# A change to a kernel

A Trainium2 kernel in raw Bass. Each change is traced through the code before it is run; then its result is given, and at the end why.

## The inputs

From the reference program:

~~~python
kernel_name = 'mk_seq_postln_d1_jaxref_r8_45a0e1'
~~~

The reference program's inputs, by name, type and shape:

~~~text
L0_attn_x: float32 [2, 1024, 128]
L0_attn_w_qkv: float32 [128, 384]
L0_attn_q_scale: float32 [8]
L0_attn_k_scale: float32 [8]
L0_attn_w_proj: float32 [128, 128]
L0_attn_b_proj: float32 [128]
L0_ffn_w1_w: float32 [512, 128]
L0_ffn_w1_s: float32 [512]
L0_ffn_w2_w: float32 [512, 128]
L0_ffn_w2_s: float32 [512]
L0_ffn_h1_w: float32 [512, 512]
L0_ffn_h1_s: float32 [512]
L0_ffn_h2_w: float32 [512, 512]
L0_ffn_h2_s: float32 [512]
L0_ffn_w3_w: float32 [128, 512]
L0_ffn_w3_s: float32 [128]
~~~

## The kernel

This version passes the check below. Parts that the changes do not touch are left out, as marked.

~~~python
from contextlib import ExitStack
import numpy as np
import concourse.bass as bass
from concourse import mybir
F32 = mybir.dt.float32
F32R = mybir.dt.float32r
BF16 = mybir.dt.bfloat16
I32 = mybir.dt.int32
ALU = mybir.AluOpType
ACT = mybir.ActivationFunctionType
AX = mybir.AxisListType
P = 128
BATCH, SEQ, DIM = 2, 1024, 128
HEADS, HD = 16, 8
TOK = BATCH * SEQ
HID = 512
CH = 512
NCH = TOK // CH
TILES = CH // P
HG = 4
NG = HEADS // HG
KT = SEQ // P
STEPS = NG * KT
BLOCKS = CH // 32
PARTS = 2
QROWS = PARTS * PARTS * HD
MPARTS = 3
HM = HID // P
VW = HD + 1
EPS_RMS, EPS_LN = 1e-6, 1e-5
LOGIT_BOUND = 60.0
MIX_FIRST = 19
MIX_CHUNK = 20
CHAIN_CHUNK = 29
C_S1, C_S2, C_H1, C_H2, C_W3 = 0, 4, 8, 12, 16
C_Q, C_QS, C_K, C_KS = 17, 18, 19, 20
C_QLOW, C_KLOW = 21, 22
NCOL = 23
C_S2H = NCOL
STORED = 16 * PARTS
LOADED = 16 * 3
ROWS_ONLY = 16 * 2
SHIFTED = 16 * HG
WARM = 8
KEEP_WARM = (5, 6, 2, 10, 2, 3)
WARM_STEPS = {28: 7}
ZERO_ROWS = 2
UP_SLOTS = (14, 16, 18, 20, 22, 24, 27, 28)
GATE_STEPS = (8, 10, 12, 15)
GATE_SLOTS = (21, 26, 32, 32)
HIDDEN_SLOTS = ((33, 36, 40, 42), (44, 48, 51, 52))
GELU_STEPS = (20, 26)
GELU_TILES = (((0,), (1,), (2,), (3,)), ((0, 1), (2, 3)))
ACTS = HM + len(GELU_TILES[0]) + len(GELU_TILES[1])
HELD_STEPS = (2, 14, 18, 19, 20, 22, 25, 29)
SPLIT_SLOTS = ((42, 42, 42, 43), (52, 52, 54, 55))
X_SLOT, DOWN_SLOT, Y_SLOT = 12, 56, 59
PROJ_SLOT = 5
Q, K, QS, KS, V = range(5)
W_AT = {K: 0, KS: P, Q: 2 * P, QS: 3 * P, V: 4 * P}
DIRECT = {0: 2, 2: 3, 4: 4, 8: 6, 12: 7}
LATE = ((1, Q), (2, K), (2, Q), (3, K), (3, Q))
TASKS = (("v", 1), ("proj", 0), ("swap", 0), ("var", 0),
# ... lines 64 to 67 left out
TASK_SLOTS = (5, 10, 18, 22, 23, 26, 30, 31, 34, 38, 40, 42, 46, 48, 50, 54, 56, 59, 62)
V_PAIR = 7
SQUARE_PAIRS = (11, 23, 31, 43, 51)
RINV_PAIRS = (22, 30, 38, 49, 57)
def tiles_in_turn(swaps):
    order, found = [0, 1, 2], []
    for u in range(2 * STEPS):
        if u in swaps:
            order[0], order[1] = order[1], order[0]
        found.append(order.pop(0))
        order.append(found[-1])
    assert found[-3:] == [0, 1, 2]
    return found
TILE_SWAPS = (43, 54)
TILE_OF = tiles_in_turn(TILE_SWAPS)
def gelu_count(layer, i):
    return HM + sum(len(GELU_TILES[n]) for n in range(layer)) + i + 1
def wait(eng, sem, count):
    if isinstance(count, int) and count <= 0:
        return
    eng.wait_ge(sem, count)
def build(nc, x_t, x_n, w_qkv, cols, scale_rows, bias, w_proj, w1, w2, h1, h2, w3, tables, means, eye, out):
    ctx = ExitStack()
    with ctx:
        def sb(name, shape, dt):
            return ctx.enter_context(nc.sbuf_tensor(name, shape, dt))
        def sem(name):
            return ctx.enter_context(nc.semaphore(name))
        q_scr = nc.dram_tensor("q_scr", [HEADS * QROWS, TOK], F32).ap()
        k_scr = nc.dram_tensor("k_scr", [HEADS * QROWS, TOK], F32).ap()
        m_scr = nc.dram_tensor("m_scr", [MPARTS, HEADS, TOK], BF16).ap()
# ... lines 99 to 101 left out
        col = sb("col", [P, NCOL + HM], F32)
# ... lines 103 to 106 left out
        x1, yo = (rope[:, i * CH:(i + 1) * CH].rearrange("p (t c) -> p t c", t=TILES) for i in (2, 3))
# ... lines 108 to 134 left out
        NW = 2 * HID + 2 * HM * HID + HM * P
        W1, W2, H1, H2, W3 = 0, HID, 2 * HID, 2 * HID + HM * HID, 2 * HID + 2 * HM * HID
        STAGE = HM * HID
# ... lines 138 to 140 left out
        act_o = ffn[:, 2 * HM * CH:3 * HM * CH]
        w_hi = sb("w_hi", [P, NW], F32R)
        w_lo = sb("w_lo", [P, NW], F32R)
        x_hi = sb("x_hi", [P, CH], F32R)
        x_lo = sb("x_lo", [P, CH], F32R)
        g_hi = sb("g_hi", [P, HM, CH], F32R)
        g_lo = sb("g_lo", [P, HM, CH], F32R)
# ... lines 148 to 154 left out
        MT = HG * TILES
# ... lines 156 to 160 left out
        ps = ctx.enter_context(nc.psum_tensor("ps", [P, 8, CH], F32))
        O_BANK, MIX_BANK = 6, 7
# ... lines 163 to 218 left out
        last_given = sem("last_given")
# ... lines 220 to 223 left out
        last_up = sem("last_up")
        last_read = sem("last_read")
        last_high = sem("last_high")
        last_high_act = sem("last_high_from_scalar")
        last_x_high = sem("last_x_high")
        last_hidden = sem("last_hidden")
        last_act = sem("last_act")
        last_split = sem("last_split")
# ... lines 232 to 239 left out
        max_chain = sem("max_chain")
        block = ctx.enter_context(nc.Block())
        R_PROJ, R_X, R_DOWN, R_Y = 0, 2, 4, 5
        G_ATTN, G_X, G_SPLIT, G_Y = 0, 2, 4, 6
        HT = TILES // 2
        HC = CH // 2
        def parts_of(t, at):
            return parts[:, t % 2].rearrange("p a (i q) -> p i a q", i=2)[:, at]
        def strips(scr, g):
            return scr.rearrange("(j r) t -> j r t", j=HG)[:, bass.ds(HD * PARTS * PARTS * g, HD * PARTS * PARTS)]
        def s_tile(u):
            return ps[:, 2 * TILE_OF[u]:2 * TILE_OF[u] + 2, :]
        @block.sync
        def _(sp):
            def load_x(t):
                sp.dma_start(xT[:, t * CH:(t + 1) * CH], x_t[:, t * CH:(t + 1) * CH]).then_inc(in_x[t], 16)
            def load_tables(n, t0, t1):
                sp.dma_start(rope_t[:, :, t0:t1], tables.rearrange("p (a t) -> p a t", a=2)[:, :, t0:t1]).then_inc(in_rope[n], 16)
            sp.dma_start(wq[:, 0:2 * P], w_qkv[:, 0:2 * P]).then_inc(in_wk, 16)
            load_tables(0, 0, HC)
            sp.dma_start(wq[:, 2 * P:4 * P], w_qkv[:, 2 * P:4 * P]).then_inc(in_wq, 16)
            load_tables(1, HC, CH)
            load_x(1)
            sp.dma_start(wq[:, 4 * P:5 * P], w_qkv[:, 4 * P:5 * P]).then_inc(in_wv, 16)
            load_tables(2, CH, SEQ)
# ... lines 265 to 270 left out
            def stored_rows(k_tiles, q_tiles):
                for t in k_tiles:
                    sp.wait_ge(k_out[t], STORED)
                for t in q_tiles:
                    sp.wait_ge(q_out[t], STORED)
            def load_rows(dst, scr, g, t0, count, signal):
                sp.dma_start(dst.bitcast(F32), strips(scr, g)[:, :, bass.ds(t0, count)]).then_inc(signal, 16)
            def load_group(c, g, shifted=False, values=True, free=True):
                slot = g % 2
                if free:
# ... lines 281 to 291 left out
            def maxima(n, c, g):
                sp.wait_ge(max_split, n + 1)
                load_rows(ka[:, 0], k_scr, g, c // 2 * SEQ, SEQ, max_in)
                load_rows(qa[:, 0], q_scr, g, c * CH, CH, max_in)
                sp.wait_ge(max_rows, n + 1)
                for i in range(MPARTS):
                    sp.dma_start(m_scr[i, bass.ds(HG * g, HG), bass.ds(c * CH, CH)],
                                 max_row[i * MT:(i + 1) * MT, :]).then_inc(max_stored, 16)
# ... lines 300 to 342 left out
        def _(pool):
            pool.dma_start(col[:, 0:NCOL], cols).then_inc(in_cols, 16)
            pool.dma_start(srow[:], scale_rows).then_inc(in_scales, 16)
            pool.memset(v_all[:], 1.0).then_inc(v_ones, 1)
            pool.memset(ones_k[:], 1.0).then_inc(ones_set, 1)
            pool.memset(mhalf[:], -0.5).then_inc(half_set, 1)
            pool.wait_ge(half_set, 1)
            def stage(dst, src, blocks, signal):
                pool.dma_start(dst.rearrange("p (k o) -> p k o", k=blocks), src.rearrange("(k p) o -> p k o", p=P)).then_inc(signal, 16)
            def store(n, t, at):
                rows = (k_scr, q_scr)[at][:, t * CH:(t + 1) * CH].rearrange("(r b a) t -> r b a t", b=PARTS, a=PARTS)
                for i in range(PARTS):
                    pool.wait_ge(parts_done, PARTS * n + i + 1)
                    pool.dma_start((rows[:, i, :, :], rows[:, :, i, :])[at],
                                 parts_of(t, at)[:, i:i + 1, :].bitcast(F32).to_broadcast([P, PARTS, CH])).then_inc((k_out, q_out)[at][t], 16)
            pool.wait_ge(qk_proj, 4)
            stage(h1_raw, h1, HM, in_h1)
            store(0, 0, 0)
            store(1, 0, 1)
            store(2, 1, 0)
            stage(h2_raw, h2, HM, in_h2)
            pool.wait_ge(h1_taken, 1)
            stage(w_raw[:, W1:W1 + HID], w1, 1, in_w123)
            stage(w_raw[:, W2:W2 + HID], w2, 1, in_w123)
            stage(w_raw[:, 2 * HID:2 * HID + HM * P], w3, HM, in_w123)
            store(3, 1, 1)
            store(4, 2, 0)
            store(5, 2, 1)
            store(6, 3, 0)
            store(7, 3, 1)
            def rsqrt(n):
                pool.wait_ge(var1, n + 1)
                pool.tensor_tensor(rs[:], ve[:], mhalf[:], ALU.pow).then_inc(rstd, 1)
            def finish(c):
                rsqrt(2 * c)
                rsqrt(2 * c + 1)
                pool.wait_ge(y_ready, c + 1)
                pool.dma_start(out.rearrange("(t p) c -> p t c", p=P)[:, bass.ds(c * TILES, TILES), :], yo).then_inc(stored, 16)
                pool.wait_ge(stored, 16 * (c + 1))
                pool.nop().then_inc(yo_free, 1)
            pool.nop().then_inc(yo_free, 1)
            with pool.Fori(0, NCH - 1) as c:
                finish(c)
            for n in range(4):
                tiles = slice((n % 2) * HT, (n % 2 + 1) * HT)
                pool.wait_ge(last_var, n + 1)
                pool.tensor_tensor(rs[:, tiles], ve[:, tiles], mhalf[:, tiles], ALU.pow).then_inc(last_rstd, 1)
        @block.tensor
        def _(pe):
            def proj(i, bank, t):
                return pe.matmul(bank, wq[:, W_AT[i]:W_AT[i] + P], xT[:, t * CH:(t + 1) * CH], start=True, stop=True)
            def proj_half(i, bank, hf):
                return pe.matmul(bank, wq[:, W_AT[i]:W_AT[i] + P], xT[:, hf * HC:(hf + 1) * HC], start=True, stop=True)
            def project_v(bank, t):
                for i in range(TILES):
                    mm = pe.matmul(bank[:, i * P:(i + 1) * P], xT[:, t * CH + i * P:t * CH + (i + 1) * P], wq[:, W_AT[V]:W_AT[V] + P],
                                   start=True, stop=True)
                return mm
            def variance(bank, squares):
                return pe.matmul(bank, mean8[:], squares, start=True, stop=True)
# ... lines 403 to 427 left out
            def values(c, step):
                g, kt = divmod(step, KT)
                pe.wait_ge(exp_done, 64 * c + 2 * step + 2)
                if kt == 0:
                    wait(pe, o_copied, 4 * c + g)
                for h in range(HG):
                    v = v_all[:, 0, g, kt, h, :] if isinstance(c, int) and c == 0 and g < 2 else va[:, g % 2, kt, h, :]
                    mm = pe.matmul(ps[32 * h:32 * h + VW, O_BANK, :], v, probs[:, step % 4, h, :],
                                   start=(kt == 0), stop=(kt == KT - 1))
                mm.then_inc(pv_done, 1)
            use = [0]
            def mix(base):
                n = use[0]
                use[0] += 1
                wait(pe, mix_free, base + n)
                return ps[:, MIX_BANK, :]
            def project(base, c):
                bank = mix(base)
                pe.wait_ge(attn_turned, c + 1)
                for i in range(TILES):
                    mm = pe.matmul(bank[:, i * P:(i + 1) * P], attnT[:, i * P:(i + 1) * P], wp[:], start=True, stop=True)
                mm.then_inc(mix_ready, 1)
            def x_transpose(base, c):
                bank = mix(base)
                pe.wait_ge(x1_ready, c + 1)
                for i in range(TILES):
                    mm = pe.transpose(bank[:, i * P:(i + 1) * P], x1[:, i, :], ident[:])
                mm.then_inc(mix_ready, 1)
            def w_at(col0):
                return w_hi[:, col0:col0 + P], w_lo[:, col0:col0 + P]
            def up(base, c, i, passes):
                m, w = i // 2, (W1, W2)[i % 2]
                bank = mix(base)
                pe.wait_ge(xs_ready, c + 1)
                todo = [(a, x) for a in w_at(w + m * P)[:1 + (passes > 2)] for x in (x_hi[:], x_lo[:])]
                for j, (a, x) in enumerate(todo):
                    mm = pe.matmul(bank, a, x, start=(j == 0), stop=(j == len(todo) - 1))
                mm.then_inc(mix_ready, 1)
            def from_tiles(bank, c, layer, w_of, first, passes):
                for k in range(HM):
                    if first:
                        pe.wait_ge(g_ready, 12 * c + HM * layer + k + 1)
                    todo = [(w, x) for w in w_at(w_of(k))[:1 + (passes > 2)] for x in (g_hi[:, k, :], g_lo[:, k, :])]
                    for i, (w, x) in enumerate(todo):
                        mm = pe.matmul(bank, w, x, start=(k == 0 and i == 0), stop=(k == HM - 1 and i == len(todo) - 1))
                mm.then_inc(mix_ready, 1)
            def hidden(base, c, layer, m, passes):
                from_tiles(mix(base), c, layer, lambda k: (H1, H2)[layer] + k * HID + m * P, m == 0, passes)
            def down(base, c, passes):
                from_tiles(mix(base), c, 2, lambda k: W3 + k * P, True, passes)
            def y_transpose(base, c):
                bank = mix(base)
                pe.wait_ge(yT_ready, c + 1)
                for i in range(TILES):
                    mm = pe.transpose(bank[:, i * P:(i + 1) * P], yT[:, i * P:(i + 1) * P], ident[:])
                mm.then_inc(mix_ready, 1)
            def ffn_at(base, c, slot, passes):
                if slot == PROJ_SLOT:
                    project(base, c)
                if slot == X_SLOT:
                    x_transpose(base, c)
                if slot in UP_SLOTS:
                    up(base, c, UP_SLOTS.index(slot), passes)
                for layer in range(2):
                    if slot in HIDDEN_SLOTS[layer]:
                        hidden(base, c, layer, HIDDEN_SLOTS[layer].index(slot), passes)
                if slot == DOWN_SLOT:
                    down(base, c, passes)
                if slot == Y_SLOT:
                    y_transpose(base, c)
# ... lines 498 to 515 left out
            def keep_warm(count, bank=MIX_BANK):
                for _ in range(count):
                    pe.matmul(ps[:, bank, :], warm[:, 0:P], warm[:], start=True, stop=True)
            def zero_rows(count):
                keep_warm(count, O_BANK)
            def first_chunk(shifted):
# ... lines 522 to 540 left out
                assert use[0] == len(TASKS) == MIX_FIRST
            def chunk(c, passes, shifted):
                base = MIX_CHUNK * (c - 1) + MIX_FIRST
                use[0], given = 0, 0
                for step in range(STEPS):
                    logits(c, step, 0, shifted)
                    if passes and step in WARM_STEPS:
                        pe.wait_ge(mix_free, base + use[0])
                        keep_warm(WARM_STEPS[step])
                    logits(c, step, 1, shifted)
                    ffn_at(base, c - 1, 2 * step, passes)
                    if step and step not in HELD_STEPS:
                        for done in range(given, step):
                            values(c, done)
                        given = step
                    elif not step:
                        values(c - 1, STEPS - 1)
                    ffn_at(base, c - 1, 2 * step + 1, passes)
            def last_layer(done, bank0, layer, w_of, tiles, passes):
                for k in range(HM):
                    order = [(m, part) for m in range(tiles) for part in range(2)]
                    if k < HM - 1:
                        order.sort(key=lambda at: at[1])
                    for n, (m, part) in enumerate(order):
                        if order.index((0, part)) == n:
                            if part:
                                pe.wait_ge(last_split, HM * layer + k + 1)
                            elif layer == 2 and k >= HM // 2:
                                pe.wait_ge(last_high_act, k - HM // 2 + 1)
                            else:
                                pe.wait_ge(last_high, HM * layer + k + 1)
                        if layer == 0 and k == 0 and part == 0:
                            pe.wait_ge(last_read, m // 2 + 1)
                        for i, a in enumerate(w_at(w_of(k, m))[:1 + (passes > 2)]):
                            mm = pe.matmul(ps[:, bank0 + m, :], a, (g_hi, g_lo)[part][:, k, :], start=(k == 0 and part == 0 and i == 0),
                                           stop=(k == HM - 1 and part == 1 and i == (passes > 2)))
                        if k == HM - 1 and part == 1:
                            mm.then_inc(done, 1)
            def last_chunk(passes):
                c = NCH - 1
                def turned(step, bank0, src, after=(0, 0)):
                    for hf in range(2):
                        pe.wait_ge(last_given, step + hf + 1)
                        for i in range(HT):
                            mm = pe.transpose(ps[:, bank0 + hf, i * P:(i + 1) * P], src(hf * HT + i), ident[:])
                        mm.then_inc(last_ready, 1)
                        keep_warm(after[hf])
                pe.wait_ge(mix_free, MIX_CHUNK * (NCH - 1) + MIX_FIRST)
                keep_warm(KEEP_WARM[0])
                values(c, STEPS - 1)
                keep_warm(KEEP_WARM[1])
                for hf in range(2):
                    pe.wait_ge(last_given, G_ATTN + hf + 1)
                    for i in range(HT):
                        mm = pe.matmul(ps[:, 4 + hf, i * P:(i + 1) * P], attnT[:, (hf * HT + i) * P:(hf * HT + i + 1) * P], wp[:],
                                       start=True, stop=True)
                    mm.then_inc(last_ready, 1)
                    keep_warm(KEEP_WARM[2 + hf])
                turned(G_X, 0, lambda i: x1[:, i, :], KEEP_WARM[4:6])
                pe.wait_ge(last_given, G_SPLIT + 2)
                for m in range(HM):
                    for i, w in enumerate((W1, W2)):
                        terms = [(a, x) for a in w_at(w + m * P)[:1 + (passes > 2)] for x in (x_hi[:], x_lo[:])]
                        for j, (a, x) in enumerate(terms):
                            mm = pe.matmul(ps[:, 2 * m + i, :], a, x, start=(j == 0), stop=(j == len(terms) - 1))
                        mm.then_inc(last_up, 1)
                last_layer(last_hidden, 0, 0, lambda k, m: H1 + k * HID + m * P, HM, passes)
                last_layer(last_hidden, HM, 1, lambda k, m: H2 + k * HID + m * P, HM, passes)
                last_layer(last_ready, 0, 2, lambda k, m: W3 + k * P, 1, passes)
                turned(G_Y, 1, lambda i: yT[:, i * P:(i + 1) * P])
            def later_chunks(passes, shifted):
                with pe.Fori(1, NCH) as c:
                    chunk(c, passes, shifted)
                    assert use[0] == MIX_CHUNK
                last_chunk(passes)
            pe.wait_ge(warm_set, 1)
            for _ in range(WARM):
                pe.matmul(ps[:, MIX_BANK, :], warm[:, 0:P], warm[:], start=True, stop=True)
            pe.wait_ge(in_wk, 16)
            pe.wait_ge(in_x_first, 16)
            proj_half(K, ps[:, 0, 0:HC], 0).then_inc(qk_proj, 1)
            proj_half(KS, ps[:, 1, 0:HC], 0).then_inc(qk_proj, 1)
            pe.wait_ge(in_means, 16)
            pe.wait_ge(sq_done, 1)
            variance(ps[:, 5, 0:HC], sq_k[:, 0:HC]).then_inc(var_ready, 1)
            pe.wait_ge(in_wq, 16)
            pe.wait_ge(in_x[0], 16)
            proj(Q, ps[:, 2, :], 0).then_inc(qk_proj, 1)
            proj(QS, ps[:, 3, :], 0).then_inc(qk_proj, 1)
            proj_half(K, ps[:, 4, 0:HC], 1).then_inc(qk_proj, 1)
            pe.wait_ge(ln_done, 1)
            proj_half(KS, ps[:, 5, 0:HC], 1).then_inc(qk_proj, 1)
            pe.wait_ge(sq_done, 2)
            pe.wait_ge(rot_done, 2)
# ... lines 635 to 641 left out
            pe.wait_ge(sq_done, 3)
            variance(ps[:, 0, 0:HC], sq_k[:, HC:CH]).then_inc(var_ready, 1)
            pe.wait_ge(v_evac, 1)
            pe.wait_ge(sq_done, 4)
# ... lines 646 to 690 left out
        def _(act):
            act.dma_start(xT[:, 0:HC], x_t[:, 0:HC]).then_inc(in_x_first, 16)
            act.dma_start(xT[:, HC:CH], x_t[:, HC:CH]).then_inc(in_x[0], 16)
            act.dma_start(mean8[:], means).then_inc(in_means, 16)
            act.preload_act_table_set("natural_log_exp_and_others")
            act.wait_ge(consts, 1)
            def square(bank, dst):
                nc.scalar.activation(dst, bank, ACT.Square).then_inc(sq_done, 1)
            def logarithm(n, bank, dst):
                act.wait_ge(var_ready, n)
                nc.scalar.activation(dst, bank, ACT.Ln, bias=eps_c[:]).then_inc(ln_done, 1)
            def inverse_root(ln, dst):
                act.wait_ge(ln_done, ln)
                nc.scalar.activation(dst, dst, ACT.Exp, scale=-0.5).then_inc(rinv_done, 1)
            def copy_v(t, bank):
                for i in range(TILES):
                    ins = nc.scalar.copy(v_all[:, 0, :, t * TILES + i, :, 0:HD],
                                         bank[:, i * P:(i + 1) * P].rearrange("p (g h d) -> p g h d", g=NG, h=HG))
                ins.then_inc(v_evac, 1)
# ... lines 710 to 728 left out
            def late_v(n):
                act.wait_ge(mix_ready, n + 1)
                copy_v(1, ps[:, MIX_BANK, :])
                act.wait_ge(v_evac, 2)
                act.nop().then_inc(mix_free, 1)
            def late_square(n):
                act.wait_ge(mix_ready, TASKS.index(("proj", n)) + 1)
                if n >= 2:
                    act.wait_ge(parts_done, PARTS * (n + 2))
                nc.scalar.activation(late_sets[n % 2][0], ps[:, MIX_BANK, :], ACT.Square).then_inc(late_sq, 1)
            def late_inverse_root(n):
                at = TASKS.index(("var", n))
                dst = late_sets[n % 2][0]
                act.wait_ge(mix_ready, at + 1)
                nc.scalar.activation(dst, ps[:, MIX_BANK, :], ACT.Ln, bias=eps_c[:]).then_inc(mix_free, 1)
                act.wait_ge(mix_free, at + 1)
                nc.scalar.activation(dst, dst, ACT.Exp, scale=-0.5).then_inc(rinv_done, 1)
            def exp(c, u):
                step, pair = divmod(u, 2)
                act.wait_ge(qk_ready, 64 * c + u + 1)
                if pair == 0:
                    wait(act, pv_done, 32 * c + step - 3)
                nc.scalar.activation(probs[:, step % 4, 2 * pair:2 * pair + 2, :], s_tile(u), ACT.Exp).then_inc(exp_done, 1)
            def gate(c, m):
                act.wait_ge(pre_ready, ACTS * c + m + 1)
                nc.scalar.activation(act_o[:, m * CH:(m + 1) * CH], pre_a[:, m * CH:(m + 1) * CH], ACT.Tanh, scale=0.5).then_inc(act_done, 1)
            def gelu(c, layer):
                for i, tiles in enumerate(GELU_TILES[layer]):
                    act.wait_ge(pre_ready, ACTS * c + gelu_count(layer, i))
                    cols = slice(tiles[0] * CH, (tiles[-1] + 1) * CH)
                    nc.scalar.activation(act_o[:, cols], pre_a[:, cols], ACT.Gelu).then_inc(act_done, 1)
            for u in range(2 * STEPS):
                exp(0, u)
                if u == V_PAIR:
                    late_v(TASKS.index(("v", 1)))
                if u in SQUARE_PAIRS:
                    late_square(SQUARE_PAIRS.index(u))
                if u in RINV_PAIRS:
                    late_inverse_root(RINV_PAIRS.index(u))
            act.preload_act_table_set("exp_and_others")
            with act.Fori(1, NCH) as c:
                for step in range(STEPS):
                    for pair in range(2):
                        exp(c, 2 * step + pair)
                    if step in GATE_STEPS:
                        gate(c - 1, GATE_STEPS.index(step))
                    if step in GELU_STEPS:
                        gelu(c - 1, GELU_STEPS.index(step))
            act.preload_act_table(ACT.Silu)
            for hf in range(2):
                act.wait_ge(last_ready, R_X + hf + 1)
                nc.scalar.copy(x_hi[:, hf * HC:(hf + 1) * HC], ps[:, hf, 0:HC]).then_inc(last_x_high, 1)
            for m in range(HM):
                act.wait_ge(last_up, 2 * m + 1)
                nc.scalar.activation(act_o[:, m * CH:(m + 1) * CH], ps[:, 2 * m, :], ACT.Silu, scale=col[:, C_S1 + m:C_S1 + m + 1]).then_inc(last_act, 1)
            act.preload_act_table(ACT.Gelu)
            for layer in range(2):
                for m in range(HM):
                    act.wait_ge(last_hidden, HM * layer + m + 1)
                    act.wait_ge(last_split, HM * layer + m + 1)
                    nc.scalar.activation(act_o[:, m * CH:(m + 1) * CH], ps[:, HM * layer + m, :], ACT.Gelu,
                                         scale=col[:, (C_H1, C_H2)[layer] + m:(C_H1, C_H2)[layer] + m + 1]).then_inc(last_act, 1)
            act.wait_ge(last_act, 3 * HM)
            for m in range(HM // 2, HM):
                nc.scalar.copy(g_hi[:, m, :], act_o[:, m * CH:(m + 1) * CH]).then_inc(last_high_act, 1)
        @block.vector
        def _(dve):
            links = [0]
            def link(ins, base):
                links[0] += 1
                ins.then_inc(chain, 1)
                dve.wait_ge(chain, base + links[0])
            nc.vector.memset(warm[:], 0.0).then_inc(warm_set, 1)
            nc.vector.memset(eps_c[:], EPS_RMS)
            nc.vector.memset(ones_c[:], 1.0).then_inc(consts, 1)
            dve.wait_ge(in_cols, 16)
            link(nc.vector.tensor_scalar(col[:, C_Q:C_QS + 1], col[:, C_Q:C_QS + 1], HD ** -0.5, None, ALU.mult), 0)
            nc.vector.tensor_scalar(col[:, C_S2H:C_S2H + HM], col[:, C_S2:C_S2 + HM], 0.5, None, ALU.mult)
            dve.wait_ge(in_scales, 16)
            for i in range(2):
# ... lines 809 to 814 left out
            def turned_by(bank, of, t, dst):
                table, at = ((cosT, (C_Q, C_K)), (sinT, (C_QS, C_KS)))[of >= QS]
                half = (t % 2) * CH
                return nc.vector.scalar_tensor_tensor(out=dst, in0=bank, scalar=col[:, at[of % 2]:at[of % 2] + 1],
                                                      in1=table[:, half:half + CH], op0=ALU.mult, op1=ALU.mult)
            def turned_half(bank, of, hf, dst):
                table, at = ((cosT, (C_Q, C_K)), (sinT, (C_QS, C_KS)))[of >= QS]
                return nc.vector.scalar_tensor_tensor(out=dst, in0=bank, scalar=col[:, at[of % 2]:at[of % 2] + 1],
                                                      in1=table[:, hf * HC:(hf + 1) * HC], op0=ALU.mult, op1=ALU.mult)
            def rope_of(count, h, rot, rinv, n):
                dve.wait_ge(rot_done, count)
                link(nc.vector.tensor_tensor(h, h, rot, ALU.add), 0)
                dve.wait_ge(rinv_done, n)
                link(nc.vector.tensor_tensor(h, h, rinv, ALU.mult), 0)
            written = [0]
            def direct_rows(h, lo, n, g, low, dst):
                src = spread[:, 0:n]
                wait(dve, direct, written[0])
                written[0] += 1
                link(nc.vector.stream_shuffle(src, h[:, lo:lo + n], [HD * g + m // 4 for m in range(32)]), 0)
                link(nc.vector.tensor_copy(x_hi[:, 0:n], src), 0)
                nc.vector.scalar_tensor_tensor(out=dst, in0=x_hi[:, 0:n].bitcast(F32), scalar=col[:, low:low + 1], in1=src,
                                               op0=ALU.mult, op1=ALU.add).then_inc(direct, 1)
            def rows_parts(n, t, at, h):
                if t >= 2:
                    dve.wait_ge((k_out, q_out)[at][t - 2], STORED)
                dst = parts_of(t, at)
                nc.vector.tensor_copy(dst[:, 0, :], h).then_inc(parts_done, 1)
                dve.wait_ge(parts_done, PARTS * n + 1)
                nc.vector.tensor_tensor(dst[:, 1, :], h, dst[:, 0, :].bitcast(F32), ALU.subtract).then_inc(parts_done, 1)
            first, second = slice(0, HC), slice(HC, CH)
            dve.wait_ge(qk_proj, 2)
# ... lines 847 to 877 left out
            def mixed(base):
                n = use[0]
                use[0] += 1
                dve.wait_ge(mix_ready, base + n + 1)
                return n
            mix_bank = ps[:, MIX_BANK, :]
            def turn_o(c, g):
                dve.wait_ge(pv_done, KT * (4 * c + g + 1))
                nc.vector.transpose(o_tok[:, g % 2, :], ps[:, O_BANK, :]).then_inc(o_copied, 1)
                dve.wait_ge(o_copied, 4 * c + g + 1)
            def normalise(cb, g, blocks=slice(0, BLOCKS)):
                o = o_tok[:, g % 2, :].rearrange("p (b r) -> p b r", r=32)[:, blocks]
                link(nc.vector.reciprocal(rden[:, blocks], o[:, :, HD]), cb)
                n = blocks.stop - blocks.start
                return nc.vector.tensor_tensor(attn[:, blocks, g * HD:(g + 1) * HD], o[:, :, 0:HD],
                                               rden[:, blocks, None].to_broadcast([P, n, HD]), ALU.mult)
            def turn_attention(c, cb):
                turn_o(c, NG - 1)
                link(normalise(cb, NG - 1), cb)
                nc.vector.transpose(attnT, attn[:].rearrange("p b r -> p (b r)")).then_inc(attn_turned, 1)
                dve.wait_ge(attn_turned, c + 1)
            def layer_norm(cb, src):
                for i in range(TILES):
                    ins = nc.vector.bn_stats(stats[:, i, :], src[:, i, :])
                link(ins, cb)
                nc.vector.memset(ve[:], 0.0)
                for i in range(TILES):
                    ins = nc.vector.bn_aggr(mv[:, i, :], stats[:, i, :])
                link(ins, cb)
                nc.vector.tensor_scalar(ve[:], mv[:, :, 1], EPS_LN, None, ALU.add).then_inc(var1, 1)
            def scale_rows_of(n, src, dst):
                dve.wait_ge(rstd, n)
                for i in range(TILES):
                    ins = nc.vector.tensor_scalar(dst[:, i, :], src[:, i, :], mv[:, i, 0:1], rs[:, i:i + 1],
                                                  ALU.subtract, ALU.mult)
                return ins
            def split(cb, src, hi, lo):
                link(nc.vector.tensor_copy(hi, src), cb)
                return nc.vector.tensor_tensor(lo, src, hi.bitcast(F32), ALU.subtract)
            def residual(base, cb, c):
                n = mixed(base)
                xr = xb[:].rearrange("p t c -> p (t c)")[:, bass.ds(c * CH, CH)]
                nc.vector.tensor_tensor(r1[:].rearrange("p t c -> p (t c)"), mix_bank, xr, ALU.add).then_inc(mix_free, 1)
                dve.wait_ge(mix_free, base + n + 1)
                layer_norm(cb, r1)
                scale_rows_of(2 * c + 1, r1, x1).then_inc(x1_ready, 1)
            def split_x(base, cb):
                n = mixed(base)
                split(cb, mix_bank, x_hi[:], x_lo[:]).then_inc(mix_free, 1)
                dve.wait_ge(mix_free, base + n + 1)
                dve.nop().then_inc(xs_ready, 1)
            def pre_activation(base, m, c0, signal, gated=False):
                n = mixed(base)
                a, b = (v[:, m * CH:(m + 1) * CH] for v in (pre_a, pre_b))
                if gated:
                    ins = nc.vector.scalar_tensor_tensor(out=b, in0=mix_bank, scalar=col[:, c0 + m:c0 + m + 1], in1=a,
                                                         op0=ALU.mult, op1=ALU.mult)
                else:
                    ins = nc.vector.tensor_scalar(a, mix_bank, col[:, c0 + m:c0 + m + 1], None, ALU.mult)
                ins.then_inc(mix_free, 1)
                if signal:
                    dve.wait_ge(mix_free, base + n + 1)
                    dve.nop().then_inc(pre_ready, 1)
            def split_tile(cb, m):
                cols_m = act_o[:, m * CH:(m + 1) * CH]
                return split(cb, cols_m, g_hi[:, m, :], g_lo[:, m, :])
            def gate(cb, c, m):
                a, b = (v[:, m * CH:(m + 1) * CH] for v in (act_o, pre_b))
                dve.wait_ge(act_done, ACTS * c + m + 1)
                link(nc.vector.scalar_tensor_tensor(out=a, in0=a, scalar=1.0, in1=b, op0=ALU.add, op1=ALU.mult), cb)
                split_tile(cb, m).then_inc(g_ready, 1)
            def gelu_split(cb, c, layer, m):
                i = next(i for i, tiles in enumerate(GELU_TILES[layer]) if m in tiles)
                dve.wait_ge(act_done, ACTS * c + gelu_count(layer, i))
                split_tile(cb, m).then_inc(g_ready, 1)
            def scale_y(base, c):
                n = mixed(base)
                nc.vector.tensor_scalar(yT, mix_bank, col[:, C_W3:C_W3 + 1], None, ALU.mult).then_inc(mix_free, 1)
                dve.wait_ge(mix_free, base + n + 1)
                dve.nop().then_inc(yT_ready, 1)
            def finish(base, cb, c):
                n = mixed(base)
                nc.vector.tensor_tensor(r1[:].rearrange("p t c -> p (t c)"), mix_bank,
                                        x1.rearrange("p t c -> p (t c)"), ALU.add).then_inc(mix_free, 1)
                dve.wait_ge(mix_free, base + n + 1)
                layer_norm(cb, r1)
                dve.wait_ge(yo_free, c + 1)
                scale_rows_of(2 * c + 2, r1, yo).then_inc(y_ready, 1)
            def ffn_at(base, cb, c, slot):
                if slot == PROJ_SLOT:
                    residual(base, cb, c)
                if slot == X_SLOT:
                    split_x(base, cb)
                if slot in UP_SLOTS:
                    i = UP_SLOTS.index(slot)
                    pre_activation(base, i // 2, (C_S1, C_S2H)[i % 2], i % 2 == 1, gated=i % 2 == 1)
                for m in range(HM):
                    if slot == GATE_SLOTS[m]:
                        gate(cb, c, m)
                for layer in range(2):
                    if slot in HIDDEN_SLOTS[layer]:
                        m = HIDDEN_SLOTS[layer].index(slot)
                        pre_activation(base, m, (C_H1, C_H2)[layer], any(m == tiles[-1] for tiles in GELU_TILES[layer]))
                    for m in range(HM):
                        if slot == SPLIT_SLOTS[layer][m]:
                            gelu_split(cb, c, layer, m)
                if slot == DOWN_SLOT:
                    scale_y(base, c)
                if slot == Y_SLOT:
                    finish(base, cb, c)
            def late_products(n):
                h = late_sets[n % 2][1]
                mixed(0)
                t, of = LATE[n]
                dve.wait_ge(late_sq, n + 1)
                turned_by(mix_bank, of, t, h).then_inc(mix_free, 1)
            def late_swap(n):
                t, of = LATE[n]
                k = mixed(0)
                use[0] += 1
                turned_by(mix_bank, of + QS, t, late_sets[n % 2][2]).then_inc(mix_free, 1)
                dve.wait_ge(mix_free, k + 1)
            def late_sum(n):
                h, rot = late_sets[n % 2][1:]
                link(nc.vector.tensor_tensor(h, h, rot, ALU.add), 0)
            def late_rows(n):
                a, h = late_sets[n % 2][:2]
                t, of = LATE[n]
                dve.wait_ge(rinv_done, 5 + n)
                link(nc.vector.tensor_tensor(h, h, a, ALU.mult), 0)
                rows_parts(3 + n, t, 1 - of, h)
            def late_v(t):
                k = mixed(0)
                for i in range(TILES):
                    ins = nc.vector.tensor_copy(v_all[:, t // 2, :, (t % 2) * TILES + i, :, 0:HD],
                                                mix_bank[:, i * P:(i + 1) * P].rearrange("p (g h d) -> p g h d", g=NG, h=HG))
                ins.then_inc(mix_free, 1)
                dve.wait_ge(mix_free, k + 1)
                dve.nop().then_inc(v_evac, 1)
            w_max = stats[:].rearrange("p t s -> p (t s)")
            def split_weights(raw, at, n):
                hi = w_hi[:, at:at + n]
                link(nc.vector.tensor_copy(hi, raw), 0)
                return nc.vector.tensor_tensor(w_lo[:, at:at + n], raw, hi.bitcast(F32), ALU.subtract)
            def largest_low(i, at, n):
                return nc.vector.tensor_reduce(w_max[:, i:i + 1], w_lo[:, at:at + n].bitcast(F32), AX.X, ALU.max, apply_absolute_value=True)
            def turn_group(g):
                turn_o(0, g)
                link(normalise(0, g), 0)
            def first_chunk():
                half = HM * HID // 2
                use[0] = 1
                def split_half(raw, at, i):
                    return split_weights(raw[:, i * half:(i + 1) * half], at + i * half, half)
                late_products(0)
# ... lines 1033 to 1079 left out
            def chunk(c, base, cb):
                for step in range(STEPS):
                    g, kt = divmod(step, KT)
                    ffn_at(base, cb, c - 1, 2 * step)
                    if kt == 0 and g:
                        turn_o(c, g - 1)
                        link(normalise(cb, g - 1), cb)
                    if step == 0:
                        turn_attention(c - 1, cb)
                    ffn_at(base, cb, c - 1, 2 * step + 1)
            def max_link(ins, n, k):
                ins.then_inc(max_chain, 1)
                dve.wait_ge(max_chain, 5 * n + k)
# ... lines 1093 to 1127 left out
            def last_norm(hf, a, b):
                tiles = range(hf * HT, (hf + 1) * HT)
                link(nc.vector.tensor_tensor(half_of(r1[:].rearrange("p t c -> p (t c)"), hf), a, b, ALU.add), cb)
                for i in tiles:
                    ins = nc.vector.bn_stats(stats[:, i, :], r1[:, i, :])
                link(ins, cb)
                for i in tiles:
                    ins = nc.vector.bn_aggr(mv[:, i, :], stats[:, i, :])
                link(ins, cb)
                nc.vector.tensor_scalar(ve[:, tiles[0]:tiles[-1] + 1], mv[:, tiles[0]:tiles[-1] + 1, 1], EPS_LN, None, ALU.add).then_inc(last_var, 1)
            def last_scaled(n, hf, dst):
                dve.wait_ge(last_rstd, n + 1)
                for i in range(hf * HT, (hf + 1) * HT):
                    ins = nc.vector.tensor_scalar(dst[:, i, :], r1[:, i, :], mv[:, i, 0:1], rs[:, i:i + 1], ALU.subtract, ALU.mult)
                return ins
            def last_split_tile(layer, m):
                src, hi, lo = act_o[:, m * CH:(m + 1) * CH], g_hi[:, m, :], g_lo[:, m, :]
                if layer == 2 and m >= HM // 2:
                    dve.wait_ge(last_high_act, m - HM // 2 + 1)
                else:
                    nc.vector.tensor_copy(hi, src).then_inc(last_high, 1)
                    dve.wait_ge(last_high, HM * layer + m + 1)
                nc.vector.tensor_tensor(lo, src, hi.bitcast(F32), ALU.subtract).then_inc(last_split, 1)
            dve.wait_ge(pv_done, KT * NG * NCH)
            a_tok = attn[:].rearrange("p b r -> p (b r)")
            for hf in range(2):
                blocks = slice(hf * BLOCKS // 2, (hf + 1) * BLOCKS // 2)
                link(nc.vector.transpose(half_of(o_tok[:, (NG - 1) % 2, :], hf), half_of(ps[:, O_BANK, :], hf)), cb)
                link(normalise(cb, NG - 1, blocks), cb)
                nc.vector.transpose(half_of(attnT, hf), half_of(a_tok, hf)).then_inc(last_given, 1)
            xr = xb[:, c * TILES:(c + 1) * TILES, :].rearrange("p t c -> p (t c)")
            for hf in range(2):
                dve.wait_ge(last_ready, R_PROJ + hf + 1)
                last_norm(hf, ps[:, 4 + hf, 0:HC], half_of(xr, hf))
            for hf in range(2):
                last_scaled(hf, hf, x1).then_inc(last_given, 1)
            for hf in range(2):
                dve.wait_ge(last_x_high, hf + 1)
                nc.vector.tensor_tensor(half_of(x_lo, hf), ps[:, hf, 0:HC], half_of(x_hi, hf).bitcast(F32), ALU.subtract).then_inc(last_given, 1)
            for m in range(HM):
                a = act_o[:, m * CH:(m + 1) * CH]
                dve.wait_ge(last_act, m + 1)
                dve.wait_ge(last_up, 2 * m + 2)
                nc.vector.scalar_tensor_tensor(out=a, in0=ps[:, 2 * m + 1, :], scalar=col[:, C_S2 + m:C_S2 + m + 1],
                                               in1=a, op0=ALU.mult, op1=ALU.mult).then_inc(last_read, 1)
                dve.wait_ge(last_read, m + 1)
                last_split_tile(0, m)
            for layer in range(2):
                for m in range(HM):
                    dve.wait_ge(last_act, HM * (layer + 1) + m + 1)
                    last_split_tile(layer + 1, m)
            dve.wait_ge(last_ready, R_DOWN + 1)
            for hf in range(2):
                nc.vector.tensor_scalar(half_of(yT, hf), half_of(ps[:, 0, :], hf), col[:, C_W3:C_W3 + 1], None, ALU.mult).then_inc(last_given, 1)
            for hf in range(2):
                dve.wait_ge(last_ready, R_Y + hf + 1)
# ... lines 1184 to 1187 left out
def kernel(**inputs):
# ... lines 1189 to 1209 left out
        "cols": np.concatenate([by_tile(a["ffn_w1_s"]), by_tile(a["ffn_w2_s"]), by_tile(a["ffn_h1_s"]), by_tile(a["ffn_h2_s"]),
                                a["ffn_w3_s"][:, None], q_s[:, None], q_s[swap][:, None], k_s[:, None], k_s[swap][:, None], q_low, k_low], axis=1),
# ... lines 1212 to 1220 left out
    for name, v in arrays.items():
        v = np.ascontiguousarray(v)
        sent[f"in_{name}"] = v
        args.append(nc.dram_tensor(f"in_{name}", v.shape, mybir.dt.from_np(v.dtype), kind="ExternalInput").ap())
    out = nc.dram_tensor("out_y", (TOK, DIM), F32, kind="ExternalOutput").ap()
# ... lines 1226 to 1229 left out
~~~

## The check

Each version is built for the chip and then run in the instruction-level simulator with its race detector on. The run must end, and the outputs must be finite and agree with the reference within bounds. A version can fail by a data race, a semaphore race, a deadlock, NaN or inf, wrong values, a read of memory that it has not written, or a refusal by the build. The simulator fills memory that was never written with NaN and refuses most reads of bytes that still belong to an earlier tile.

## Change 1, to the kernel above

~~~diff
--- before.py
+++ after.py
@@ -42,7 +42,9 @@
 ROWS_ONLY = 16 * 2
 SHIFTED = 16 * HG
 WARM = 8
-KEEP_WARM = (5, 6, 2, 10, 2, 3)
+KEEP_WARM = (5, 6, 2, 10, 2, 0)
+X_BANK = 4
+UP_IN_HALVES = 2
 WARM_STEPS = {28: 7}
 ZERO_ROWS = 2
 UP_SLOTS = (14, 16, 18, 20, 22, 24, 27, 28)
@@ -249,6 +251,10 @@
             return scr.rearrange("(j r) t -> j r t", j=HG)[:, bass.ds(HD * PARTS * PARTS * g, HD * PARTS * PARTS)]
         def s_tile(u):
             return ps[:, 2 * TILE_OF[u]:2 * TILE_OF[u] + 2, :]
+        def last_tile(layer, k):
+            if layer == 2 and k == HM // 2:
+                return x_hi[:], x_lo[:]
+            return g_hi[:, k, :], g_lo[:, k, :]
         @block.sync
         def _(sp):
             def load_x(t):
@@ -557,25 +563,26 @@
                         values(c - 1, STEPS - 1)
                     ffn_at(base, c - 1, 2 * step + 1, passes)
             def last_layer(done, bank0, layer, w_of, tiles, passes):
-                for k in range(HM):
-                    order = [(m, part) for m in range(tiles) for part in range(2)]
-                    if k < HM - 1:
-                        order.sort(key=lambda at: at[1])
-                    for n, (m, part) in enumerate(order):
-                        if order.index((0, part)) == n:
-                            if part:
-                                pe.wait_ge(last_split, HM * layer + k + 1)
-                            elif layer == 2 and k >= HM // 2:
-                                pe.wait_ge(last_high_act, k - HM // 2 + 1)
-                            else:
-                                pe.wait_ge(last_high, HM * layer + k + 1)
-                        if layer == 0 and k == 0 and part == 0:
-                            pe.wait_ge(last_read, m // 2 + 1)
-                        for i, a in enumerate(w_at(w_of(k, m))[:1 + (passes > 2)]):
-                            mm = pe.matmul(ps[:, bank0 + m, :], a, (g_hi, g_lo)[part][:, k, :], start=(k == 0 and part == 0 and i == 0),
-                                           stop=(k == HM - 1 and part == 1 and i == (passes > 2)))
-                        if k == HM - 1 and part == 1:
-                            mm.then_inc(done, 1)
+                apart = HM - 2 if layer == 1 else HM - 1
+                order = [(k, m, part) for k in range(apart) for part in range(2) for m in range(tiles)]
+                order += [(k, m, part) for m in range(tiles) for k in range(apart, HM) for part in range(2)]
+                met = set()
+                for k, m, part in order:
+                    if (k, part) not in met:
+                        met.add((k, part))
+                        if part:
+                            pe.wait_ge(last_split, HM * layer + k + 1)
+                        elif layer == 2 and k >= HM // 2:
+                            pe.wait_ge(last_high_act, k - HM // 2 + 1)
+                        else:
+                            pe.wait_ge(last_high, HM * layer + k + 1)
+                    if layer == 0 and k == 0 and part == 0:
+                        pe.wait_ge(last_read, m // 2 + 1)
+                    for i, a in enumerate(w_at(w_of(k, m))[:1 + (passes > 2)]):
+                        mm = pe.matmul(ps[:, bank0 + m, :], a, last_tile(layer, k)[part], start=(k == 0 and part == 0 and i == 0),
+                                       stop=(k == HM - 1 and part == 1 and i == (passes > 2)))
+                    if k == HM - 1 and part == 1:
+                        mm.then_inc(done, 1)
             def last_chunk(passes):
                 c = NCH - 1
                 def turned(step, bank0, src, after=(0, 0)):
@@ -596,14 +603,20 @@
                                        start=True, stop=True)
                     mm.then_inc(last_ready, 1)
                     keep_warm(KEEP_WARM[2 + hf])
-                turned(G_X, 0, lambda i: x1[:, i, :], KEEP_WARM[4:6])
-                pe.wait_ge(last_given, G_SPLIT + 2)
-                for m in range(HM):
+                turned(G_X, X_BANK, lambda i: x1[:, i, :], KEEP_WARM[4:6])
+                def last_up_of(m, cols, done):
                     for i, w in enumerate((W1, W2)):
-                        terms = [(a, x) for a in w_at(w + m * P)[:1 + (passes > 2)] for x in (x_hi[:], x_lo[:])]
+                        terms = [(a, x) for a in w_at(w + m * P)[:1 + (passes > 2)] for x in (x_hi[:, cols], x_lo[:, cols])]
                         for j, (a, x) in enumerate(terms):
-                            mm = pe.matmul(ps[:, 2 * m + i, :], a, x, start=(j == 0), stop=(j == len(terms) - 1))
-                        mm.then_inc(last_up, 1)
+                            mm = pe.matmul(ps[:, 2 * m + i, cols], a, x, start=(j == 0), stop=(j == len(terms) - 1))
+                        if done:
+                            mm.then_inc(last_up, 1)
+                for hf in range(2):
+                    pe.wait_ge(last_given, G_SPLIT + hf + 1)
+                    for m in range(UP_IN_HALVES):
+                        last_up_of(m, slice(hf * HC, (hf + 1) * HC), hf == 1)
+                for m in range(UP_IN_HALVES, HM):
+                    last_up_of(m, slice(0, CH), True)
                 last_layer(last_hidden, 0, 0, lambda k, m: H1 + k * HID + m * P, HM, passes)
                 last_layer(last_hidden, HM, 1, lambda k, m: H2 + k * HID + m * P, HM, passes)
                 last_layer(last_ready, 0, 2, lambda k, m: W3 + k * P, 1, passes)
@@ -777,20 +790,23 @@
             act.preload_act_table(ACT.Silu)
             for hf in range(2):
                 act.wait_ge(last_ready, R_X + hf + 1)
-                nc.scalar.copy(x_hi[:, hf * HC:(hf + 1) * HC], ps[:, hf, 0:HC]).then_inc(last_x_high, 1)
+                nc.scalar.copy(x_hi[:, hf * HC:(hf + 1) * HC], ps[:, X_BANK + hf, 0:HC]).then_inc(last_x_high, 1)
             for m in range(HM):
                 act.wait_ge(last_up, 2 * m + 1)
                 nc.scalar.activation(act_o[:, m * CH:(m + 1) * CH], ps[:, 2 * m, :], ACT.Silu, scale=col[:, C_S1 + m:C_S1 + m + 1]).then_inc(last_act, 1)
             act.preload_act_table(ACT.Gelu)
-            for layer in range(2):
-                for m in range(HM):
-                    act.wait_ge(last_hidden, HM * layer + m + 1)
-                    act.wait_ge(last_split, HM * layer + m + 1)
-                    nc.scalar.activation(act_o[:, m * CH:(m + 1) * CH], ps[:, HM * layer + m, :], ACT.Gelu,
-                                         scale=col[:, (C_H1, C_H2)[layer] + m:(C_H1, C_H2)[layer] + m + 1]).then_inc(last_act, 1)
-            act.wait_ge(last_act, 3 * HM)
-            for m in range(HM // 2, HM):
-                nc.scalar.copy(g_hi[:, m, :], act_o[:, m * CH:(m + 1) * CH]).then_inc(last_high_act, 1)
+            def last_gelu(layer, m):
+                act.wait_ge(last_hidden, HM * layer + m + 1)
+                act.wait_ge(last_split, HM * layer + m + 1)
+                nc.scalar.activation(act_o[:, m * CH:(m + 1) * CH], ps[:, HM * layer + m, :], ACT.Gelu,
+                                     scale=col[:, (C_H1, C_H2)[layer] + m:(C_H1, C_H2)[layer] + m + 1]).then_inc(last_act, 1)
+            for m in range(HM):
+                last_gelu(0, m)
+            for m in range(HM):
+                last_gelu(1, m)
+                if m >= HM // 2:
+                    act.wait_ge(last_act, 2 * HM + m + 1)
+                    nc.scalar.copy(last_tile(2, m)[0], act_o[:, m * CH:(m + 1) * CH]).then_inc(last_high_act, 1)
         @block.vector
         def _(dve):
             links = [0]
@@ -1141,7 +1157,8 @@
                     ins = nc.vector.tensor_scalar(dst[:, i, :], r1[:, i, :], mv[:, i, 0:1], rs[:, i:i + 1], ALU.subtract, ALU.mult)
                 return ins
             def last_split_tile(layer, m):
-                src, hi, lo = act_o[:, m * CH:(m + 1) * CH], g_hi[:, m, :], g_lo[:, m, :]
+                src = act_o[:, m * CH:(m + 1) * CH]
+                hi, lo = last_tile(layer, m)
                 if layer == 2 and m >= HM // 2:
                     dve.wait_ge(last_high_act, m - HM // 2 + 1)
                 else:
@@ -1163,7 +1180,7 @@
                 last_scaled(hf, hf, x1).then_inc(last_given, 1)
             for hf in range(2):
                 dve.wait_ge(last_x_high, hf + 1)
-                nc.vector.tensor_tensor(half_of(x_lo, hf), ps[:, hf, 0:HC], half_of(x_hi, hf).bitcast(F32), ALU.subtract).then_inc(last_given, 1)
+                nc.vector.tensor_tensor(half_of(x_lo, hf), ps[:, X_BANK + hf, 0:HC], half_of(x_hi, hf).bitcast(F32), ALU.subtract).then_inc(last_given, 1)
             for m in range(HM):
                 a = act_o[:, m * CH:(m + 1) * CH]
                 dve.wait_ge(last_act, m + 1)
~~~

### Trace

1. The hunks in order.
   - Constants: `KEEP_WARM[5]` goes from 3 to 0, and `X_BANK = 4` and `UP_IN_HALVES = 2` are new.
   - `last_tile(layer, k)` gives `x_hi`/`x_lo` for layer 2, k = 2, and `g_hi`/`g_lo` otherwise.
   - `last_layer`: new visiting order, with layer 1 changing at `apart = HM - 2`; operands come from `last_tile`.
   - `last_chunk`: x transposes go to banks 4 and 5. Up products for m = 0, 1 run in column halves on banks 0..3; m = 2, 3 run whole on banks 4..7. `last_up` increments only at hf = 1 or in the whole form.
   - ScalarE: x copy from banks 4, 5; `last_gelu`; high copies interleaved with the layer 1 Gelus.
   - VectorE: `last_split_tile` uses `last_tile`; x_lo reads `X_BANK + hf`.

2. Banks 4 and 5 for the x transposes. The projection wrote them, and `last_norm(hf, ps[:, 4 + hf, 0:HC], ...)` reads them. Can PE overwrite bank 4 or 5 before that read? PE waits `last_given` at 3 and 4 (`G_X + hf + 1`). VectorE raises these in `last_scaled`, issued after both `last_norm` calls, each of whose adds passes through `link`, a wait on `chain`. Both reads have completed by then. ScalarE reads bank 4 at `last_ready` 3 while PE fills bank 5, and VectorE touches bank 4 only after `last_x_high` 1. When VectorE reads bank 4, ScalarE may be on bank 5. No bank is shared at any of these points.

3. Up products, hf = 0. PE waits `last_given >= 5`, raised by the x_lo half 0 subtract, which itself waited `last_x_high` 1. So columns 0..255 of both x tensors are written. At the same time ScalarE or VectorE may write columns 256..511, disjoint from what PE reads. PE writes banks 0..3, while the others may read bank 5. Who last used banks 0..3? The score tiles, read by the exps; `values(c, STEPS - 1)` waited for the final `exp_done` of the chunk. Ordered.

4. Two groups in one bank: bank 0 columns 0..255 close at hf = 0, then hf = 1 starts a group on columns 256..511 with `start=True`. The Trainium skill's PSUM page says the first flag clears bits over the whole bank but not data; the first half needs no further addition, so its numbers remain. The groups for banks 0, 1, 2, 3 run one after another at each half, none left open across another start in the same bank. Values hold.

5. hf = 1 waits `last_given >= 6`, so all x is written and banks 4 and 5 have been fully read before m = 2 writes them. m = 3 writes banks 6 and 7. Bank 6 was last read by the VectorE transposes from `O_BANK`; each leads through links to `last_given` 1 and 2. Bank 7 carried only `keep_warm` writes, on PE itself, after the `mix_free` wait. Removing three warm matmuls removes no wait.

6. `last_up` values: hf = 1 gives m0 → 1, 2 and m1 → 3, 4; the whole ones give 5, 6 and 7, 8. ScalarE waits 2m+1 = 1, 3, 5, 7 and VectorE 2m+2 = 2, 4, 6, 8. Each count is reached after bank 2m or 2m+1 has both halves. PE is alone on the semaphore.

7. `last_layer`, layer 0: k = 0..2 with part outer and m inner, then per m k = 3 parts 0, 1. The old sort by part was stable, giving the same sequence. Layer 2 with one tile is likewise the same. The `met` set puts each wait at the first use of (k, part), as `order.index` did; the `last_read` waits `m // 2 + 1` still precede k = 0 part 0 writes to banks 0..3.

8. Layer 1: k = 0, 1 for all m, then m = 0 with k = 2 (waits `last_high` 7, `last_split` 7) and k = 3 (8, 8), then m = 1..3. Start is at k = 0 part 0 and stop at k = 3 part 1; bank 4+m keeps its bits between, being its own bank. Could this cycle? `last_split` 8 needs `last_act` 8, which needs `last_hidden` 4, finished in layer 0. No cycle.

9. With this order tile 0's completion (`last_hidden` 5) frees only g[0] and g[1]; g[2] is still read by m = 1..3. Does anything write g[2] early? Layer 2's splits: tile 0 after `last_act` 9 (hidden 5) writes g[0]; tile 1 writes g[1]. Tile 2 would be the hazard at hidden 7, but `last_tile(2, 2)` sends it to x_hi/x_lo. Tile 3 writes g[3] after `last_act` 12, hence hidden 8, when all layer 1 reads are done. The redirection closes it.

10. Are x_hi and x_lo free at that time? Their PE readers are the up products, before layer 0 on PE, whose matmuls complete in order per the Trainium skill's TensorE page; hidden 7 follows. VectorE's own x_hi reads raised `last_given` 5, 6, which PE waited on. The redirected bytes are idle.

11. ScalarE tail: gelu(1,2) makes `last_act` 11; the wait is 2·4+2+1 = 11, then the copy gives `last_high_act` 1. gelu(1,3) makes 12, wait 12, copy gives 2. gelu(1,3) needs hidden 8 and `last_split` 8, neither depending on the copy's consumer. VectorE tile 2 waits `last_act` 11 and `last_high_act` 1, subtracts x_hi, writes x_lo, raises `last_split` 11. PE k = 2 waits `last_high_act` 1 and `last_split` 11 and reads x_hi, x_lo: the same name on all three engines. Tile 3 uses 2 and 12.

12. Bank reuse: layer 1's banks 4..7 start after `last_high` 5, which VectorE raises after `last_read` 4; ScalarE's Silu reads precede each `last_read`. Layer 2's bank 0 starts after `last_high` 9, behind gelu(1,0) and so behind gelu(0,0). During layer 1, gelu reads bank 4 while PE writes bank 5 onward.

13. Legality: the halves are 256-column F32R operands, the width `proj_half` uses; x_hi is `[P, CH]` F32R like one g tile. No buffer is added.

14. Weighing: no fault was met. The riskiest new access is the ScalarE write of layer 2's tile 2 while PE still runs layer 1's last tile; `return x_hi[:], x_lo[:]` keeps it off g[2]. The forecast is a pass.

Verdict before the run: it passes the check (chance of passing: 92 in 100).

### Result

The version passed the check. It also gave the right result on a Trainium2 chip.

## Why change 1 passed

A near version failed with a data race:

~~~text
RaceCondition: Single-core race (core 0)
WRITE(g_hi) without proper synchronization with prior op READ(g_hi) which is PE instruction #1519, but this WRITE is only synchronized with PE instructions through #1518.
Prior Instruction I-1960 :  PE Matmult out=[dt.float32@ps_set+3584:[[4096, 128], [1, 512]]] in=[dt.float32r@g_hi_set+1024:[[2048, 128], [1, 512]], dt.float32r@w_hi_set+4480:[[5632, 128], [1, 128]]] start_tensor_calc=False stop_tensor_calc=False tile_size=(128, 128) tile_position=(0, 0) 
[cut]
~~~

From that version to this one:

~~~diff
--- before.py
+++ after.py
@@ -252,4 +252,8 @@
         def s_tile(u):
             return ps[:, 2 * TILE_OF[u]:2 * TILE_OF[u] + 2, :]
+        def last_tile(layer, k):
+            if layer == 2 and k == HM // 2:
+                return x_hi[:], x_lo[:]
+            return g_hi[:, k, :], g_lo[:, k, :]
         @block.sync
         def _(sp):
@@ -576,5 +580,5 @@
                         pe.wait_ge(last_read, m // 2 + 1)
                     for i, a in enumerate(w_at(w_of(k, m))[:1 + (passes > 2)]):
-                        mm = pe.matmul(ps[:, bank0 + m, :], a, (g_hi, g_lo)[part][:, k, :], start=(k == 0 and part == 0 and i == 0),
+                        mm = pe.matmul(ps[:, bank0 + m, :], a, last_tile(layer, k)[part], start=(k == 0 and part == 0 and i == 0),
                                        stop=(k == HM - 1 and part == 1 and i == (passes > 2)))
                     if k == HM - 1 and part == 1:
@@ -803,5 +807,5 @@
                 if m >= HM // 2:
                     act.wait_ge(last_act, 2 * HM + m + 1)
-                    nc.scalar.copy(g_hi[:, m, :], act_o[:, m * CH:(m + 1) * CH]).then_inc(last_high_act, 1)
+                    nc.scalar.copy(last_tile(2, m)[0], act_o[:, m * CH:(m + 1) * CH]).then_inc(last_high_act, 1)
         @block.vector
         def _(dve):
@@ -1154,5 +1158,6 @@
                 return ins
             def last_split_tile(layer, m):
-                src, hi, lo = act_o[:, m * CH:(m + 1) * CH], g_hi[:, m, :], g_lo[:, m, :]
+                src = act_o[:, m * CH:(m + 1) * CH]
+                hi, lo = last_tile(layer, m)
                 if layer == 2 and m >= HM // 2:
                     dve.wait_ge(last_high_act, m - HM // 2 + 1)
~~~

Change 1 could break most easily in layer 1. With `apart = HM - 2`, tiles k = 2 and 3 are visited once per m, so m = 3 still reads `g_hi[:, 2, :]` after m = 2 has raised `last_hidden` to 7. That count releases `last_gelu(1, 2)`, then `last_act` 11, then the early high copy of layer 2's tile 2. `return x_hi[:], x_lo[:]` sends the copy and the matching low part elsewhere. Those buffers' last PE readers before that write are the up products, which come before layer 0.

The near version copied to `g_hi[:, m, :]`. The message's read fits exactly: `ps_set+3584` is 7 x 512, so bank 7, layer 1, m = 3. `g_hi_set+1024` is k = 2. `w_hi_set+4480` is H2 3072 + 1024 + 384. That is the first matmul after m = 2's last one, which fits PE #1519 against a write ordered only through #1518. The cut message does not print the write; in the code the only write of `g_hi` tile 2 that `last_hidden` 7 releases is ScalarE's copy.

Tile 3 stays in g, because its copy waits for `last_act` 12 and so for `last_hidden` 8, after every layer 1 read. The deciding rule comes from the code and the message: a semaphore count orders only the work finished before its increment. The chip run gave the right result; the near version on a chip is not run.

The trace in hindsight. Step 9 decided it: it found that g[2] is still read by m = 3 when `last_hidden` is 7, and named the redirect as what closes it. Step 10 showed the redirected bytes idle, and step 11 counted `last_act` 11, `last_high_act` 1 and `last_split` 11, which recount correctly.

The result settles the other open risks as well: the half-width groups of step 4, banks 4 and 5 in step 2, and the possible cycle in step 8. The simulator pass shows no race there, and the chip run adds a right result. Steps 2, 3 and 5 took `half_of` and the link base `cb` on trust, since their definitions are in left-out lines.

To carry over. When a matmul loop is reordered so one output tile finishes early, list which input tiles the remaining outputs still read, and check every write released by that early completion against them. If a write is redirected to another buffer, check that buffer's last readers and that all producers and consumers use the new name.
